# A change to a kernel

A Trainium2 kernel in raw Bass. Each change is traced through the code before it is run; then its result is given, and at the end why.

## The inputs

From the reference program:

~~~python
kernel_name = 'mk_flamingo_gated_d2_seqx_r8_fbb3c4'
~~~

The reference program's inputs, by name, type and shape:

~~~text
x: float32 [16, 128, 256]
ctx_2048: float32 [16, 128, 256]
g_xattn: float32 [2]
g_ffn: float32 [2]
L0_ffn_W_syn: float32 [1024, 256]
L0_ffn_b_syn: float32 [1024]
L0_ffn_W_out: float32 [256, 1024]
L0_ffn_b_out: float32 [256]
L0_ffn_gamma: float32 [256]
L0_ffn_beta: float32 [256]
L1_xattn_ssm_kernel: float32 [16, 256]
L1_xattn_D: float32 [16]
L1_ffn_gate_w: float32 [64, 256]
L1_ffn_w_gate_up: float32 [64, 352, 256]
L1_ffn_w_down: float32 [64, 256, 176]
L1_ffn_ws_gate_up: float32 [704, 256]
L1_ffn_ws_down: float32 [256, 352]
~~~

## The kernel

This version passes the check below. Parts that the changes do not touch are left out, as marked.

~~~python
import concourse.bass as bass
from concourse import mybir
from contextlib import ExitStack
def build(nc, x, ctxn, ctxT, ctxH, toep, gates_in, wsynT, woutT, bsyn, bout, gamma, beta, ssm_D,
          gateT, wexp, wd1, wsgu, wsd, out):
    f32, bf16, i32, u32 = mybir.dt.float32, mybir.dt.bfloat16, mybir.dt.int32, mybir.dt.uint32
    ALU = mybir.AluOpType
    ACT = mybir.ActivationFunctionType
    AX = mybir.AxisListType
    P = 128
    NT = 16
    D = 256
    N = 1024
    NH, HD = 16, 8
# ... lines 15 to 24 left out
    DENS = N * 0.1755
# ... lines 26 to 28 left out
    K = 6
# ... lines 30 to 34 left out
    CT, CE, CW = D, D + 1, D + 1 + K
# ... lines 36 to 40 left out
    ODD = 64
    TAKEN = -3e38
    LAG = 4
    xs_rows = nc.dram_tensor("xs_rows", (E * T + P, ROW), f32, kind="Internal").ap()
    rows_v = xs_rows[0:E * T, :].rearrange("(e c) d -> e c d", c=T)
    acc = [nc.dram_tensor(f"acc{i}", (T + 2 * P, D), f32, kind="Internal").ap() for i in range(2)]
    kv_rows = nc.dram_tensor("kv_rows", (NH, P, 2 * NT * NCOL), f32, kind="Internal").ap()
    co_rows = nc.dram_tensor("co_rows", (NPAIR, P, 2 * NT * NCOL), f32, kind="Internal").ap()
    x_rows = nc.dram_tensor("x_rows", (T, D), f32, kind="Internal").ap()
    with ExitStack() as ctx:
        def sb(name, shape, dt=f32):
            return ctx.enter_context(nc.sbuf_tensor(name, shape, dt))
        def sem(name):
            return ctx.enter_context(nc.semaphore(name))
# ... lines 55 to 61 stand in the diff
        qx = Z[:, 0:2 * NT * NH * WIDE].rearrange("p (l b h w) -> p l b h w", l=2, b=NT, h=NH)
        H2 = sb("H2", [P, NT, D])
        qT = sb("qT", [P, 2, NT, P])
        wt = sb("wt", [P, 4, N])
        wsyn = wt[:, 0:2, :]
        wout = wt[:, 2:4, :].rearrange("p a n -> p (a n)").rearrange("p (c d) -> p c d", c=8)
        hh = sb("hh", [P, 4, N])
        hidden, hidT = hh[:, 0:2, :], hh[:, 2:4, :]
        attn = hidT[:, 0, :].rearrange("p (a e d) -> p a e d", a=2, e=2)
        qn = hidT[:, 1, 0:512].rearrange("p (a d) -> p a d", a=2)
        vTs = hidT[:, 1, 512:1024].rearrange("p (a e s) -> p a e s", a=2, e=2)
        ctx_s = sb("ctx_s", [P, 2, D])
        ctxT_s = sb("ctxT_s", [P, 2, 2, P])
        ctxH_s = sb("ctxH_s", [P, 2, 2, NT, WIDE])
        toep_s = sb("toep_s", [P, 2, 2, P])
        tdiag = sb("tdiag", [P, 2, P])
        hs = sb("hs", [P, 2, D])
        hTs = sb("hTs", [P, 2, 2, P])
        bsyn_b = sb("bsyn_b", [P, N])
        bout_b = sb("bout_b", [P, D])
        gam_b = sb("gam_b", [P, D])
        bet_b = sb("bet_b", [P, D])
        D_b = sb("D_b", [P, NH])
        ident = sb("ident", [P, P])
        onesf = sb("onesf", [P, P])
# ... lines 87 to 100 left out
        wabs = sb("wabs", [P, 2])
        wsc = sb("wsc", [P, 2])
        wcut = sb("wcut", [P, 2])
        wneg = sb("wneg", [P, 2])
# ... lines 105 to 109 left out
        up = sb("up", [P, NT], u32); dn = sb("dn", [P, NT], u32)
# ... lines 111 to 117 left out
        H = Z[:, 12032:12032 + NT * ROW].rearrange("p (t d) -> p t d", t=NT)
        back = [b.rearrange("p (t d) -> p t d", t=NT) for b in (qT[:, :, :, :].rearrange("p l b i -> p (l b i)"), Z[:, 0:NT * D])]
# ... lines 120 to 125 left out
        xs_sb = Z[:, 4096:4096 + 8 * ROW].rearrange("p (a b d) -> p a b d", a=4, b=2)
        w_sb = Z[:, 6272:6272 + WS * (2 * GU + D)].rearrange("p (a f) -> p a f", a=WS)
        xTs = qTf.rearrange("p (u k t) -> p u k t", u=NPAIR, k=2)
        xT = xTs[:, 0:2]
        base = xTs.rearrange("p u k t -> p u (k t)")
        wtf = wt[:, :, :].rearrange("p a n -> p (a n)")
        wsgu_sb = wtf[:, 0:2 * 2 * FSH].rearrange("p (k f) -> p k f", k=2)
        wgu_sb = w_sb[:, :, 0:2 * GU].rearrange("p a (k f) -> p a k f", k=2)
        wd0_sb = w_sb[:, :, 2 * GU:2 * GU + D]
        wd1_sb = wtf[:, 1408:1408 + WS * D].rearrange("p (a d) -> p a d", a=WS)
        hidf = hidden[:, :, :].rearrange("p a n -> p (a n)")
        hid0 = hidf[:, 0:512].rearrange("p (a t) -> p a t", a=2)
        hid1 = hidf[:, 512:1024].rearrange("p (a t) -> p a t", a=2)
        hidTf = hidT[:, :, :].rearrange("p a n -> p (a n)")
        kv_sq = qTf[:, 0:4 * NT * NCOL].rearrange("p (a m b r) -> p a m b r", a=2, m=2, b=NT)
        kvb = sb("kvb", [P, 2, 2 * NT * NCOL])
# ... lines 142 to 147 stand in the diff
        wsd_sb = sb("wsd_sb", [P, 3, D])
        gate_sb = sb("gate_sb", [P, 2, E])
        tri = sb("tri", [P, P], bf16)
        trii = sb("trii", [E, E], bf16)
        ones = sb("ones", [P, P], bf16)
        iota_e = sb("iota_e", [P, E])
        iota_row = sb("iota_row", [P, E])
        pid = sb("pid", [P, 1])
        dump = sb("dump", [P, 1])
        lg = sb("lg", [P, 2, 2, E])
        top8 = sb("top8", [P, 2, 2, 8])
        idx8 = sb("idx8", [P, 2, 2, 8], u32)
        top6 = sb("top6", [P, 2, 2, 8])
        lgr = sb("lgr", [P, 2, 2, E])
# ... lines 162 to 164 left out
        e6 = sb("e6", [P, 2, 2, K])
# ... lines 166 to 171 left out
        slot = sb("slot", [P, NT, K], i32)
        wsel = sb("wsel", [P, 4, 2, K])
# ... lines 174 to 192 left out
        psum = ctx.enter_context(nc.psum_tensor("psum", [P, 8, 512], f32))
        banks = [psum[:, i, :] for i in range(8)]
# ... lines 195 to 197 left out
        junk = qT[:, :, :, :].rearrange("p l b i -> p (l b i)").bitcast(bf16).rearrange("p (t n) -> p t n", n=N)
        ajunk = hh[:, :, :].rearrange("p a n -> p (a n)").bitcast(bf16).rearrange("p (t n) -> p t n", n=N)
        x_in = [sem(f"x_in{c}") for c in range(4)]
        gates_on, small_in = sem("gates_on"), sem("small_in")
        wraw_in = sem("wraw_in")
        consts = sem("consts")
        w_ready = sem("w_ready")
        wabs_ready = sem("wabs_ready")
        ones_done = sem("ones_done")
# ... lines 207 to 216 left out
        attn_ready = sem("attn_ready")
# ... lines 218 to 270 left out
        scattered = sem("scattered")
# ... lines 272 to 288 left out
        padded = sem("padded")
# ... lines 290 to 313 left out
        def alone(eng, name):
            eng.sem_inc(tick[name], 1)
        def there(t):
            return type(t) is not int or 0 <= t < NT
        def later(t):
            return type(t) is not int or t >= 2
# ... lines 320 to 332 left out
        def _(sp):
            def load_x(c):
                sp.dma_start(X[:, 4 * c:4 * c + 4, :], x[4 * c:4 * c + 4].rearrange("b p d -> p b d")).then_inc(x_in[c], 16)
            def load_ctx(b, par):
                sp.dma_start(ctx_s[:, par, :], ctxn[b]).then_inc(ctx_in[par], 16)
                sp.dma_start(ctxT_s[:, par], ctxT[b].rearrange("(k p) s -> p k s", p=P)).then_inc(ctx_in[par], 16)
            def load_ctxH(h):
                sp.dma_start(ctxH_s[:, h % 2].rearrange("p l b i -> p (l b i)"), ctxH[h]).then_inc(ctxH_in[h % 2], 16)
            def keep_kv(h):
                sp.wait_ge(kv_ready, h + 1)
                if h < EARLY_HEADS:
                    sp.dma_start(kv_rows[h], kv_st[:, h % 3].rearrange("p m b r -> p (m b r)")).then_inc(kv_out[h % 3], 16)
                else:
                    sp.dma_start(kv_rows[h], kv_sq[:, h % 2].rearrange("p m b r -> p (m b r)")).then_inc(kvq_out[h % 2], 16)
# ... lines 347 to 355 stand in the diff
                sp.wait_ge(v_scaled, b - 1)
                load_ctx(b, b % 2)
                if b == 2:
                    load_ctxH(0)
# ... lines 360 to 365 stand in the diff
                    load_ctxH(h + 2)
            for h in range(NT - 5, NH):
                keep_kv(h)
                if h + 2 < NH:
                    load_ctxH(h + 2)
            def load_toep(h, par):
                sp.dma_start(toep_s[:, par].rearrange("p c l -> p (c l)"), toep[h]).then_inc(head_in[par], 16)
            def load_products(h, dst, done):
                if h < EARLY_HEADS:
                    sp.wait_ge(kv_out[h % 3], 16 * (h // 3) + 16)
                else:
                    sp.wait_ge(kvq_out[h % 2], 16 * ((h - EARLY_HEADS) // 2) + 16)
                sp.dma_start(dst, kv_rows[h]).then_inc(done, 16)
            def load_early(i):
                load_toep(2 * i, i % 2)
                load_products(2 * i, kvb[:, i % 2], kv_in[i % 2])
            def load_even(i):
                sp.wait_ge(co_out[i % 2], 16 * (i // 2) + 16)
                sp.dma_start(kv[:, 0].rearrange("p m b r -> p (m b r)"), co_rows[i]).then_inc(kv_in[0], 16)
# ... lines 385 to 390 stand in the diff
            sp.dma_start(wsd_sb[:, 0:2, :], wsd[0:2 * P, :].rearrange("(c p) d -> p c d", p=P)).then_inc(ws_in, 16)
            sp.dma_start(wsd_sb[0:96, 2, :], wsd[2 * P:FSH, :]).then_inc(ws_in, 16)
            for i in range(NPAIR):
                if i + 2 < NPAIR:
                    sp.wait_ge(conv_done, i + 1)
                    load_early(i + 2)
                sp.wait_ge(co_ready, i + 1)
                sp.dma_start(co_rows[i], co[i % 2]).then_inc(co_out[i % 2], 16)
                if i == NPAIR - 1:
                    sp.wait_ge(p_step, 2)
                    for a_ in acc:
                        for c in range(T // P // 8):
                            sp.dma_start(a_[8 * c * P:8 * (c + 1) * P, :].rearrange("(p r) d -> p r d", r=8),
                                           fill[:, 0:1, 0:D].to_broadcast([P, 8, D])).then_inc(filled, 16)
                        sp.dma_start(a_[T:T + 2 * P, :].rearrange("(p r) d -> p r d", r=2),
                                       fill[:, 0:1, 0:D].to_broadcast([P, 2, D])).then_inc(filled, 16)
# ... lines 407 to 440 left out
            sp.wait_ge(o3_ready, NH)
            for s in range(4):
                load_weights(s, s, w_in[s])
            sp.wait_ge(scattered, 16 * NT * K)
# ... lines 445 to 465 left out
            with sp.Fori(0, n) as b:
                for j in range(2):
                    e = sp.value_load(eb_i[0:1, 0, bass.ds(2 * b + j, 1)], min_val=0, max_val=E - 1)
                    row = sp.value_load(eb_i[0:1, 1, bass.ds(2 * b + j, 1)], min_val=0, max_val=E * T)
                    if j == 0:
                        sp.wait_ge(o_yr, 2 * b + 1)
                        alone(sp, "sp")
# ... lines 473 to 479 left out
            alone(sp, "sp")
            sp.wait_ge(o_add, 32 * n)
            alone(sp, "sp")
# ... lines 483 to 494 left out
        def _(pool):
            pool.memset(ident[:, :], 0.0)
            pool.memset(onesf[:, :], 1.0)
# ... lines 498 to 505 left out
            def pow_input(c):
                pool.wait_ge(var_ready, c + 1)
                pool.tensor_tensor(rstd[:, 4 * c:4 * c + 4], mv[:, 4 * c:4 * c + 4, 1], neghalf[:, 0:4], ALU.pow).then_inc(rstd_ready, 1)
# ... lines 509 to 522 left out
            pow_input(0)
            def pow_tile(t, ready, done):
                pool.wait_ge(ready, t + 1)
                alone(pool, "pool")
# ... lines 527 to 530 left out
                pool.tensor_tensor(out[:, :, :, 0:HD], c[:, :, :, 3:3 + HD], c[:, :, :, 3:3 + HD], ALU.mult)
                for d, at in LOWER.items():
                    pool.tensor_tensor(out[:, :, :, at - d:at + HD], c[:, :, :, 3 - d:3 + HD], c[:, :, :, 3:3 + HD + d], ALU.mult)
                pool.tensor_tensor(out[:, :, :, NCOL - 4:NCOL], c[:, :, :, 3:7], c[:, :, :, 7:11], ALU.mult).then_inc(kv_ready, 1)
            def early_products(h):
                if h < EARLY_HEADS:
                    slot_, turn_ = kv_st[:, h % 3], h // 3
                    if turn_:
                        pool.wait_ge(kv_out[h % 3], 16 * turn_)
                else:
                    slot_, turn_ = kv_sq[:, h % 2], (h - EARLY_HEADS) // 2
                    if turn_:
                        pool.wait_ge(kvq_out[h % 2], 16 * turn_)
                if turn_ == 0:
# ... lines 545 to 552 stand in the diff
                    pool.wait_ge(hs_ready, b - 1)
                    pool.tensor_tensor(H2[:, b - 2, :], hs[:, par, :], bout_b[:, :], ALU.add)
                    pool.tensor_tensor(X[:, b - 2, :], X[:, b - 2, :], bet_b[:, :], ALU.add).then_inc(h2b_done, 1)
            for b in range(1, NT + 2):
                first_blocks(b, b % 2)
                if b >= 2:
                    early_products(b - 2)
            pool.iota(fill[:, :, CT:CT + 1], pattern=[[P, 2], [0, 1]], base=T, channel_multiplier=1,
                      allow_small_or_imprecise_dtypes=True).then_inc(c_done, 1)
            pool.wait_ge(small_in, 80)
            for i in range(NPAIR):
                par, h = i % 2, 2 * i
                if i >= 2:
                    pool.wait_ge(conv_done, i - 1)
                pool.tensor_scalar(tdiag[:, par, :], ident[:, :], D_b[:, h:h + 1], None, ALU.mult).then_inc(tdiag_ready, 1)
# ... lines 568 to 578 left out
            pool.memset(H[:, :, CW + K:ROW], 0.0).then_inc(c_done, 1)
# ... lines 580 to 582 left out
                pool.tensor_tensor(rstd[:, 2 * n:2 * n + 2], mv[:, 2 * n:2 * n + 2, 1], neghalf[:, 0:2], ALU.pow).then_inc(rstd5_ready, 1)
            def scatter(t, k):
                pool.indirect_dma_start(
                    out=xs_rows[:, :],
                    out_offset=bass.IndirectOffsetOnAxis(ap=slot[:, t, k:k + 1], axis=0),
                    in_=H[:, t, :], in_offset=None).then_inc(scattered, 16)
            pow_pair(0)
            for u in range(NPAIR):
                pool.wait_ge(slots_ready, u + 1)
                for k in range(K - 1):
                    scatter(2 * u, k)
                if u + 1 < NPAIR:
                    pow_pair(u + 1)
                scatter(2 * u, K - 1)
# ... lines 597 to 603 stand in the diff
                alone(pool, "pool")
# ... lines 605 to 612 stand in the diff
                alone(pool, "pool")
                if not (first and g < 2):
                    pool.wait_ge(added[s % 2], 32 * turn)
                    alone(pool, "pool")
                for j in range(2):
                    pool.indirect_dma_start(
                        out=acc[s % 2][:, :], out_offset=bass.IndirectOffsetOnAxis(ap=toki[:, g, j:j + 1], axis=0),
                        in_=y_sb[:, s, j, :], in_offset=None, compute_op=ALU.add).then_inc(added[s % 2], 16)
            for g in range(8):
                add_rows(0, g, True)
            with pool.Fori(1, E // 8) as i:
                for g in range(8):
                    add_rows(i, g, False)
            pool.wait_ge(added[0], 32 * (E // 2))
            with pool.Fori(0, n) as b:
                for j in range(2):
                    pool.wait_ge(o_yr, 2 * b + j + 2)
                    alone(pool, "pool")
# ... lines 631 to 634 left out
                    alone(pool, "pool")
# ... lines 636 to 643 left out
        def _(pe):
            pe.wait_ge(consts, 1)
            def scores(b, par):
                pe.wait_ge(ctx_in[par], 16 * (b - par) + 32)
                pe.wait_ge(qn_ready, b + 1)
                if later(b):
                    pe.wait_ge(attn_ready, b - 1)
                for e in range(2):
                    m = pe.matmul(psum[:, par, e * D:(e + 1) * D], ctx_s[:, par, e * P:(e + 1) * P], qn[:, par, :],
                                  start=True, stop=True)
                m.then_inc(sc_done, 1)
            def mix(b, par):
                pe.wait_ge(attn_ready, b + 1)
# ... lines 657 to 659 left out
                for e in range(2):
                    m = pe.matmul(psum[:, 2, 0:D], vTs[:, par, e, :], attn[:, par, e, :], start=(e == 0), stop=(e == 1))
                m.then_inc(pv_done, 1)
            def turn(b, par):
                pe.wait_ge(hs_ready, b + 1)
                if later(b + 1):
                    pe.wait_ge(hT_ready, b)
                for k in range(2):
                    m = pe.transpose(psum[:, 3, k * P:(k + 1) * P], hs[:, par, k * P:(k + 1) * P], ident[:, :])
                m.then_inc(hT_full, 1)
            def expand(b, par):
                pe.wait_ge(hT_ready, b + 1)
                if later(b):
                    pe.wait_ge(z_ready, b - 1)
                for c in range(2):
                    for k in range(2):
                        m = pe.matmul(psum[:, 4 + 2 * par + c, :], hTs[:, par, k, :], wsyn[:, k, c * 512:(c + 1) * 512],
                                      start=(k == 0), stop=(k == 1))
                m.then_inc(z_done, 1)
# ... lines 679 to 691 stand in the diff
                    turn(b - 2, par)
            pipeline(pe, -1, NT + 2, first_blocks)
            def conv(par, first, src):
                w = 8 * NCOL
                for g in range(2):
                    r = [src[:, (16 * m_ + 8 * g) * NCOL:(16 * m_ + 8 * g + 8) * NCOL] for m_ in range(2)]
                    pe.matmul(psum[:, first + g, 0:w], tdiag[:, par, :], r[0], start=True, stop=True)
                    pe.matmul(psum[:, first + 2 + g, 0:w], toep_s[:, par, 1, :], r[0], start=True, stop=False)
                    m = pe.matmul(psum[:, first + 2 + g, 0:w], tdiag[:, par, :], r[1], start=False, stop=True)
                m.then_inc(conv_done, 1)
            def conv_even(i):
                par = i % 2
                pe.wait_ge(kv_in[par], 16 * (i // 2) + 16)
                pe.wait_ge(tdiag_ready, 2 * i + 2)
                if i >= 2:
                    pe.wait_ge(co_ready, i - 1)
                conv(par, 4 * par, kvb[:, par])
            def conv_odd(i):
                pe.wait_ge(kv_in[1], 16 * (NPAIR // 2 + i) + 16)
                pe.wait_ge(tdiag_ready, 2 * NPAIR + i + 1)
                if i:
                    pe.wait_ge(prod_done, 2 * i)
                conv(i % 2, 0, kv[:, 1].rearrange("p m b r -> p (m b r)"))
# ... lines 715 to 726 stand in the diff
                pe.wait_ge(hid_ready, b + 1)
                if later(b):
                    pe.wait_ge(hidT_ready, b - 1)
                for c in range(8):
                    m = pe.transpose(psum[:, 2 + 2 * par + c // 4, (c % 4) * P:(c % 4 + 1) * P],
                                     hidden[:, par, c * P:(c + 1) * P], ident[:, :])
                m.then_inc(hidT_full, 1)
            def project(b, par):
                pe.wait_ge(hidT_ready, b + 1)
                if later(b):
                    pe.wait_ge(var3_ready, b - 1)
                for c in range(8):
                    m = pe.matmul(psum[:, par, 0:D], hidT[:, par, c * P:(c + 1) * P], wout[:, c, :], start=(c == 0), stop=(c == 7))
                m.then_inc(o_done, 1)
            def turn_q(b, par):
# ... lines 742 to 744 left out
                for k in range(2):
                    m = pe.transpose(psum[:, 6 + par, k * P:(k + 1) * P], hs[:, par, k * P:(k + 1) * P], ident[:, :])
# ... lines 747 to 755 left out
            def x3_turn(n):
# ... lines 757 to 761 left out
                for q in range(2):
                    for l in range(2):
                        r = quarters[(2 * n + q) % 4].rearrange("p (s l t) -> p s l t", s=4, l=2)
                        for s_ in range(4):
                            m = pe.matmul(x3p[:, q * D + l * P:q * D + (l + 1) * P], r[:, s_, l], ident[:, :],
# ... lines 767 to 808 left out
            def shared_down(w):
# ... lines 810 to 812 left out
                for j in range(2):
                    for c, (f0, fw) in enumerate(FS):
                        m = pe.matmul(s_y[:, j * D:(j + 1) * D], shid[0:fw, par, c, j * P:(j + 1) * P],
# ... lines 816 to 875 left out
            def down_pair(i, s):
                pe.wait_ge(xhid_ready, WS * i + s + 2)
                for q in range(2):
                    for j in range(2):
                        pe.matmul(pY[q][:, j * D:(j + 1) * D], hid0[:, q, j * P:(j + 1) * P],
                                  wd0_sb[:, s + q, :], start=(j == 0), stop=False, skip_group_check=True)
                for j in range(2):
                    for q in range(2):
                        r = slice(ODD * q, ODD * q + F1)
                        m = pe.matmul(pY[q][:, j * D:(j + 1) * D], hid1[r, q, j * P:(j + 1) * P],
# ... lines 886 to 912 left out
            with pe.Fori(0, n) as b:
# ... lines 914 to 921 left out
                    for g in range(2):
                        for k in range(2):
                            pe.matmul(pA[j][:, g * P:(g + 1) * P], wgu_sb[:, j, k, g * P:(g + 1) * P],
                                      xT[:, j, k, 0:P], start=(k == 0), stop=(k == 1))
                    for k in range(2):
                        m = pe.matmul(pC[j][0:GU - 2 * P, 0:P], wgu_sb[:, j, k, 2 * P:GU],
                                      xT[:, j, k, 0:P], start=(k == 0), stop=(k == 1))
                    m.then_inc(o_gu, 1)
                for j in range(2):
                    pe.wait_ge(o_hid, 2 * b + j + 1)
                    pe.matmul(pY[j][:, 0:D], hid0[:, j, 0:P], wd0_sb[:, j, :], start=True, stop=False)
                    r = slice(ODD * j, ODD * j + F1)
                    pe.matmul(pY[j][:, 0:D], hid1[r, j, 0:P], wd1_sb[r, j, :], start=False, stop=True).then_inc(o_y, 1)
# ... lines 935 to 942 stand in the diff
            def soft(b, par):
                act.wait_ge(smax_ready, b + 1)
                if later(b):
                    act.wait_ge(pv_done, b - 1)
                for e in range(2):
                    m = act.activation(attn[:, par, e, :], psum[:, par, e * D:(e + 1) * D], ACT.Exp,
                                       bias=nsmax[:, par, e:e + 1], scale=1.0 / 16, accum_out=asum[:, par, e:e + 1])
                m.then_inc(attn_ready, 1)
            def evac_h(b, par):
                act.wait_ge(hT_full, b + 1)
                if later(b):
                    act.wait_ge(z_done, b - 1)
                act.activation(hTs[:, par], psum[:, 3, 0:D].rearrange("p (k c) -> p k c", k=2), ACT.Copy).then_inc(hT_ready, 1)
            def first_blocks(b, par):
                if there(b):
                    soft(b, par)
                if there(b - 2):
                    evac_h(b - 2, par)
            def first_count(t):
                act.wait_ge(z_ready, t + 1)
                if t >= 4:
                    act.wait_ge(cnt_done, t - 3)
                act.activation(ajunk[:, t % 4, :], z[:, t, :], ACT.Sign, bias=thr[:, t:t + 1], scale=-1.0,
# ... lines 966 to 972 stand in the diff
            act.wait_ge(cnt_done, NT)
            def keep_conv(i):
                par = i % 2
                act.wait_ge(conv_done, i + 1)
                if i >= 2:
                    act.wait_ge(co_out[par], 16 * (i // 2))
                for l in range(2):
                    m = act.activation(co[par][:, l * NT * NCOL:(l + 1) * NT * NCOL].rearrange("p (g n) -> p g n", g=2),
                                       psum[:, 4 * par + 2 * l:4 * par + 2 * l + 2, 0:8 * NCOL], ACT.Copy)
                m.then_inc(co_ready, 1)
            for r in range(1, ROUNDS):
                act.wait_ge(thr_ready, r + 1)
                with act.Fori(NTD, NT) as t:
                    m = act.activation(ajunk[:, t - NTD, :], z[:, t, :], ACT.Sign, bias=thr[:, bass.ds(t, 1)], scale=-1.0,
                                       accum_out=cnt[:, bass.ds(t, 1)])
# ... lines 988 to 991 left out
            def verify(t):
                if t >= NTD:
                    act.wait_ge(below_done, t - NTD + 1)
                act.activation(junk[:, t % NTD, :], z[:, t, :], ACT.Sign, bias=hib[:, t:t + 1], scale=-BIG,
                               accum_out=below[:, t:t + 1]).then_inc(below_done, 1)
# ... lines 997 to 1000 left out
            def evac_hidden(b, par):
# ... lines 1002 to 1004 left out
                act.activation(hidT[:, par, :].rearrange("p (a n) -> p a n", a=2), psum[:, 2 + 2 * par:4 + 2 * par, :],
                               ACT.Copy).then_inc(hidT_ready, 1)
            def evac_q(b, par):
                act.wait_ge(qT_full, b + 1)
                q = psum[:, 6 + par, 0:D].rearrange("p (l h j) -> p l h j", l=2, j=HD)
# ... lines 1010 to 1021 left out
            def normalise(u):
                act.wait_ge(shift_ready, u + 1)
                for t in range(2 * u, 2 * u + 2):
                    m = act.activation(H[:, t, 0:D], X[:, t, :], ACT.Identity, bias=shift[:, t:t + 1], scale=rstd[:, t:t + 1])
# ... lines 1026 to 1029 left out
            def exponents(u):
                par = u % 2
                act.wait_ge(negmax_ready, u + 1)
                for q in range(2):
                    act.activation(e64[:, par, q], lg[:, par, q], ACT.Exp, bias=negmax[:, par, q:q + 1],
                                   accum_out=sum64[:, par, q:q + 1])
                    m = act.activation(e6[:, par, q], top8[:, par, q, 0:K], ACT.Exp, bias=negmax[:, par, q:q + 1])
# ... lines 1037 to 1094 left out
        def _(dve):
            v = {"at": 0, "k": 0}
            def link(ins):
                v["k"] += 1
                ins.then_inc(v_step, 1)
                dve.wait_ge(v_step, v["at"] + v["k"])
# ... lines 1101 to 1112 left out
            def moments(src, t, signal):
                alone(dve, "dve")
                link(dve.bn_stats(stats[:, 0, :], src))
                alone(dve, "dve")
                link(dve.bn_aggr(mvt[:, 0, :], stats[:, 0, :]))
                dve.tensor_tensor(mv[:, t, :], mvt[:, 0, :], eps2[:, :], ALU.add).then_inc(signal, 1)
            def input_moments(c):
                dve.wait_ge(x_in[c], 16)
                alone(dve, "dve")
                run(4 * c, 4 * c + 4, lambda t: dve.bn_stats(stats[:, t, :], X[:, t, :]))
                alone(dve, "dve")
                for t in range(4 * c, 4 * c + 4):
                    m = dve.bn_aggr(mvt[:, t, :], stats[:, t, :])
                link(m)
                dve.tensor_tensor(mv[:, 4 * c:4 * c + 4, :], mvt[:, 4 * c:4 * c + 4, :], eps2[:, None, :].to_broadcast([P, 4, 2]),
                                  ALU.add).then_inc(var_ready, 1)
            dve.wait_ge(consts, 1)
            input_moments(0)
            def gated():
                dve.wait_ge(small_in, 80)
# ... lines 1133 to 1153 stand in the diff
                if type(b) is int and b % 4 == 0 and b < NT - 3:
                    dve.wait_ge(rstd_ready, b // 4 + 1)
                if later(b):
                    dve.wait_ge(sc_done, b - 1)
                dve.tensor_scalar(qn[:, par, :], X[:, b, :], mv[:, b, 0:1], rstd[:, bass.ds(b, 1)], ALU.subtract, ALU.mult).then_inc(qn_ready, 1)
            def highest(b, par):
                dve.wait_ge(sc_done, b + 1)
                link(dve.tensor_reduce(smax[:, :], psum[:, par, :].rearrange("p (e d) -> p e d", e=2), AX.X, ALU.max))
                dve.tensor_scalar(nsmax[:, par, :], smax[:, :], -1.0 / 16, None, ALU.mult).then_inc(smax_ready, 1)
            def scale_v(b, par):
                dve.wait_ge(attn_ready, b + 1)
                dve.wait_ge(ctx_in[par], 16 * (b - par) + 32)
                link(dve.reciprocal(rsum[:, :], asum[:, par, :]))
                for e in range(2):
                    m = dve.tensor_scalar(vTs[:, par, e, :], ctxT_s[:, par, e, :], rsum[:, e:e + 1], None, ALU.mult)
                m.then_inc(v_scaled, 1)
            def add1(b, par):
                dve.wait_ge(pv_done, b + 1)
                m = dve.scalar_tensor_tensor(X[:, b, :], psum[:, 2, 0:D], tg[:, 0:1], X[:, b, :], ALU.mult, ALU.add)
                m.then_inc(x1_done, 1)
                dve.wait_ge(x1_done, b + 1)
                moments(X[:, b, :], b, var2_ready)
            def norm_h(b, par):
                dve.wait_ge(rstd2_ready, b + 1)
                if later(b):
                    dve.wait_ge(hT_full, b - 1)
                    dve.wait_ge(h2b_done, b - 1)
                dve.tensor_scalar(hs[:, par, :], X[:, b, :], mv[:, b, 0:1], rstd[:, bass.ds(b, 1)], ALU.subtract, ALU.mult).then_inc(hs_ready, 1)
            def keep_z(b, par):
                dve.wait_ge(z_done, b + 1)
                if type(b) is int and b == NT - 5:
                    for a in range(3):
                        dve.wait_ge(kv_out[a], 16 * (EARLY_HEADS // 3))
# ... lines 1187 to 1200 stand in the diff
                    add1(b - 1, 1 - par)
                if there(b - 4):
                    keep_z(b - 4, par)
                if there(b):
                    scale_v(b, par)
                if early == 5:
# ... lines 1207 to 1217 stand in the diff
                for b in range(first, EARLY):
                    body(b, b % 2)
                def pair(i):
                    body(2 * i, 0)
                    body(2 * i + 1, 1)
                tiles(EARLY // 2, LATE // 2, per, pair)
                for b in range(LATE, last + 1):
                    body(b, b % 2)
            dve_pipeline(-2, NT + 3, 8, first_blocks)
            dve.wait_ge(z_ready, NT)
            def count(t, at):
                return dve.tensor_scalar(junk[:, t, :], z[:, t, :], at[:, bass.ds(t, 1)], 0.0, ALU.is_ge, ALU.add,
                                         accum_out=cnt[:, bass.ds(t, 1)])
            for a in range(2):
                dve.wait_ge(kvq_out[a], 16 * ((NH - EARLY_HEADS) // 2))
            for r in range(ROUNDS):
                by_act = slice(0, NT) if r == 0 else slice(NTD, NT)
# ... lines 1235 to 1240 left out
                link(dve.tensor_scalar(cnt[:, by_act], cnt[:, by_act], -0.5, N / 2.0, ALU.mult, ALU.add))
# ... lines 1242 to 1276 left out
            def counts():
                dve.wait_ge(below_done, NT)
                link(dve.tensor_scalar(chi[:, :], below[:, :], -0.5, N / 2.0, ALU.mult, ALU.add))
# ... lines 1280 to 1282 left out
            def verdict():
                link(dve.tensor_tensor(t3[:, :], m9[:, :, 1], m9[:, :, 0], ALU.is_equal))
                link(dve.tensor_tensor(t2[:, :], t2[:, :], t3[:, :], ALU.subtract))
                link(dve.tensor_reduce(bad[:, :], t2[:, :], AX.X, ALU.min))
                dve.tensor_scalar(bad[:, :], bad[:, :], -1.0, 1.0, ALU.mult, ALU.add).then_inc(bad_ready, 1)
            mask_tile(0)
            for t in range(NT):
                if t + 1 < NT:
                    mask_tile(t + 1)
                if t == NT - 2:
                    counts()
                dve.wait_ge(masked, t + 1)
                alone(dve, "dve")
                dve.max(m9[:, t, 1:9], hh[:, t % 4, :]).then_inc(max_done, 1)
            dve.wait_ge(max_done, NT)
            verdict()
# ... lines 1299 to 1305 stand in the diff
                with dve.Fori(0, NT) as t:
                    steps = 2 * ((TOPK - 1) // 8) + 3
                    k = 1
                    dve.tensor_copy(hidden[:, 0, :], z[:, t, :]).then_inc(p_step, 1)
                    dve.wait_ge(p_step, 2 + t * steps + k)
                    for q in range((TOPK - 1) // 8):
                        alone(dve, "dve")
                        dve.max(m8[:, 0, :], hidden[:, 0, :]).then_inc(p_step, 1)
                        k += 1
                        dve.wait_ge(p_step, 2 + t * steps + k)
                        alone(dve, "dve")
                        dve.match_replace(hidden[:, 0, :], m8[:, 0, :], hidden[:, 0, :], -3e38).then_inc(p_step, 1)
                        k += 1
                        dve.wait_ge(p_step, 2 + t * steps + k)
                    alone(dve, "dve")
                    dve.max(m8[:, 0, :], hidden[:, 0, :]).then_inc(p_step, 1)
# ... lines 1322 to 1328 left out
            def make_hidden(b, par):
                if later(b):
                    dve.wait_ge(hidT_full, b - 1)
                dve.scalar_tensor_tensor(hidden[:, par, :], z[:, b, :], thr[:, bass.ds(b, 1)], z[:, b, :], ALU.is_ge, ALU.mult).then_inc(hid_ready, 1)
            def residual(b, par):
                dve.wait_ge(o_done, b + 1)
                dve.wait_ge(h2b_done, b + 1)
                link(dve.scalar_tensor_tensor(H2[:, b, :], psum[:, par, 0:D], wsc[:, 1:2], H2[:, b, :], ALU.mult, ALU.add))
                moments(H2[:, b, :], b, var3_ready)
            def add2(b):
                dve.wait_ge(rstd3_ready, b + 1)
                link(dve.scalar_tensor_tensor(H2[:, b, :], H2[:, b, :], mv[:, b, 0:1], gam_b[:, :], ALU.subtract, ALU.mult))
# ... lines 1341 to 1357 left out
            def diag(i):
                dve.wait_ge(head_in[i % 2], 16 * (NPAIR // 2 + i // 2) + 16)
                dve.wait_ge(conv_done, NPAIR + max(i - 1, 0))
                dve.scalar_tensor_tensor(tdiag[:, i % 2, :], ident[:, :], D_b[:, 2 * i + 1:2 * i + 2], toep_s[:, i % 2, 0, :], ALU.mult, ALU.add).then_inc(tdiag_ready, 1)
            def times_q(h):
                if h % 2:
                    dve.wait_ge(conv_done, NPAIR + h // 2 + 1)
                    Y = psum[:, 0:4, 0:8 * NCOL].rearrange("p g (b r) -> p g b r", r=NCOL)
# ... lines 1366 to 1383 left out
            def x3_add(n):
                dve.wait_ge(x_in[n // 2], 32)
                dve.wait_ge(o3T_done, n + 1)
                for q in range(2):
                    t = 2 * n + q
                    dve.scalar_tensor_tensor(X[:, t, :], x3p[:, q * D:(q + 1) * D], tg[:, 2:3], X[:, t, :], ALU.mult, ALU.add).then_inc(x3_done, 1)
            def x3_stats(n):
                dve.wait_ge(x3_done, 2 * n + 2)
                for t in range(2 * n, 2 * n + 2):
                    alone(dve, "dve")
                    dve.bn_stats(stats[:, t, :], X[:, t, :]).then_inc(stats_done, 1)
            def x3_moments(n):
                dve.wait_ge(stats_done, 2 * n + 2)
                alone(dve, "dve")
# ... lines 1398 to 1406 left out
            def choose(u):
                par = u % 2
                dve.wait_ge(lg_ready, u + 1)
                alone(dve, "dve")
# ... lines 1411 to 1415 left out
                link(dve.tensor_copy(top6[:, par, :, 0:K], top8[:, par, :, 0:K]))
                alone(dve, "dve")
# ... lines 1418 to 1420 left out
                dve.tensor_copy(H[:, 2 * u:2 * u + 2, CE:CE + K], idx8[:, par, :, 0:K])
            def weight_rows(u):
                par = u % 2
                dve.wait_ge(exp_done, u + 1)
                link(dve.tensor_reduce(den[:, :, 0], e6[:, par], AX.X, ALU.add))
                link(dve.scalar_tensor_tensor(den[:, :, 1], sum64[:, par], 1e-20, den[:, :, 0], ALU.mult, ALU.add))
                link(dve.reciprocal(den[:, :, 0], den[:, :, 1]))
                dve.scalar_tensor_tensor(H[:, 2 * u:2 * u + 2, CW:CW + K], e6[:, par], tg[:, 3:4],
                                         den[:, :, 0:1].to_broadcast([P, 2, K]), ALU.mult, ALU.mult)
            def place(u):
# ... lines 1431 to 1437 left out
                alone(dve, "dve")
                dve.max(slotf[:, 0, :], posr[:, 0, :])
                link(dve.max(slotf[:, 1, :], posr[:, 1, :]))
                dve.tensor_scalar(slot[:, 2 * u:2 * u + 2, :], slotf[:, :, 0:K], -1.0, None, ALU.add).then_inc(slots_ready, 1)
# ... lines 1442 to 1491 left out
            link(dve.tensor_scalar(ov_w[:, 0, :], pT[1][:, 0:E], pid[:, 0:1], 0.0, ALU.is_le, ALU.add, accum_out=ov_s[:, 0:1]))
            link(dve.tensor_scalar(ov_s[:, 1:2], ov_s[:, 0:1], float(E - 1), None, ALU.min))
            link(dve.scalar_tensor_tensor(ov_w[:, 1, :], iota_e[:, :], ov_s[:, 1:2], ov_c[:, 0, :], ALU.is_equal, ALU.mult, accum_out=ov_s[:, 2:3]))
            link(dve.scalar_tensor_tensor(ov_w[:, 2, :], iota_e[:, :], ov_s[:, 1:2], ov_c[:, 1, :], ALU.is_equal, ALU.mult, accum_out=ov_s[:, 3:4]))
# ... lines 1496 to 1521 left out
            with dve.Fori(0, n) as b:
                dve.tensor_copy(gcol[:, :], gidx[:, bass.ds(2 * b, 2)]).then_inc(gcol_ready, 1)
                dve.wait_ge(padded, 32 * b + 32)
                alone(dve, "dve")
            def weights(i, g):
                e, s = 8 * i + g, g % 4
                dve.wait_ge(xs_in[s], 16 * (2 * i + g // 4) + 16)
                for j in range(2):
                    dve.scalar_tensor_tensor(wsel[:, s, j, :], xs_sb[:, s, j, CE:CE + K], iota_e[:, bass.ds(e, 1)],
                                             xs_sb[:, s, j, CW:CW + K], ALU.is_equal, ALU.mult, accum_out=wtok[:, g, j:j + 1])
# ... lines 1532 to 1539 left out
            def weigh(i, g, first):
# ... lines 1541 to 1545 left out
                for j in range(2):
                    m = dve.tensor_scalar(y_sb[:, s, j, :], pY[par][:, j * D:(j + 1) * D], wtok[:, g, j:j + 1], None, ALU.mult)
# ... lines 1548 to 1569 left out
            with dve.Fori(0, n) as b:
                dve.tensor_copy(ovcol[:, :], rows_f[:, 2, bass.ds(2 * b, 2)]).then_inc(o_col, 1)
                dve.wait_ge(o_col, b + 1)
                for j in range(2):
                    dve.wait_ge(o_x[j], 16 * b + 16)
                    dve.wait_ge(o_free, b + 1)
                    alone(dve, "dve")
                    dve.scalar_tensor_tensor(wsel[:, j, 0, :], xs_sb[:, j, 0, CE:CE + K], ovcol[:, j:j + 1],
                                             xs_sb[:, j, 0, CW:CW + K], ALU.is_equal, ALU.mult, accum_out=wtok[:, j, 0:1])
# ... lines 1579 to 1583 left out
                for j in range(2):
                    dve.wait_ge(o_tok, 2 * b + j + 1)
                    dve.wait_ge(o_y, 2 * b + j + 1)
                    dve.tensor_scalar(y_sb[:, j, 0, :], pY[j][:, 0:D], wtok[:, j, 0:1], None, ALU.mult).then_inc(o_yr, 1)
# ... lines 1588 to 1596 left out
def kernel(**inputs):
# ... lines 1598 to 1615 left out
    arrays = {
# ... lines 1617 to 1622 left out
        "wsynT": a["L0_ffn_W_syn"].T,
        "woutT": a["L0_ffn_W_out"].T,
        "bsyn": a["L0_ffn_b_syn"],
        "bout": a["L0_ffn_b_out"],
        "gamma": a["L0_ffn_gamma"],
        "beta": a["L0_ffn_beta"],
        "ssm_D": a["L1_xattn_D"],
# ... lines 1630 to 1642 left out
~~~

## The check

Each version is built for the chip and then run in the instruction-level simulator with its race detector on. The run must end, and the outputs must be finite and agree with the reference within bounds. A version can fail by a data race, a semaphore race, a deadlock, NaN or inf, wrong values, a read of memory that it has not written, or a refusal by the build. The simulator fills memory that was never written with NaN and refuses most reads of bytes that still belong to an earlier tile.

## Change 1, to the kernel above

~~~diff
--- before.py
+++ after.py
@@ -55,7 +55,6 @@
         X = sb("X", [P, NT, D])
         Z = sb("Z", [P, NT * N])
         z = Z[:, :].rearrange("p (t n) -> p t n", n=N)
-        wraw = Z[:, 0:4 * N].rearrange("p (a n) -> p a n", a=4)
         prods = Z[:, 9920:9920 + 2048]
         kv = Z[:, 7168:7168 + 4 * NT * NCOL].rearrange("p (a m b r) -> p a m b r", a=2, m=2, b=NT)
         kv_st = Z[:, 12256:12256 + 6 * NT * NCOL].rearrange("p (a m b r) -> p a m b r", a=3, m=2, b=NT)
@@ -142,6 +141,7 @@
         co_1 = sb("co_1", [P, 2 * NT * NCOL])
         co = [wtf[:, 0:2 * NT * NCOL], co_1[:, :]]
         kvbf = kvb[:, :, :].rearrange("p a n -> p (a n)")
+        wraw = [Z[:, 0:2 * N].rearrange("p (a n) -> p a n", a=2), kvbf[:, 0:2 * N].rearrange("p (a n) -> p a n", a=2)]
         quarters = [hidTf[:, 0:1024], hidTf[:, 1024:2048], kvbf[:, 0:1024], kvbf[:, 1024:2048]]
         y_sb = hidTf.rearrange("p (a b d) -> p a b d", a=4, b=2)
         fill = sb("fill", [P, 2, ROW])
@@ -347,9 +347,7 @@
             load_x(0)
             load_ctx(0, 0)
             load_ctx(1, 1)
-            sp.dma_start(wraw[:, 0:2, :], wsynT.rearrange("(k p) n -> p k n", p=P)).then_inc(wraw_in, 16)
-            sp.dma_start(wraw[:, 2:4, :].rearrange("p a n -> p (a n)").rearrange("p (c d) -> p c d", c=8),
-                         woutT.rearrange("(c p) d -> p c d", p=P)).then_inc(wraw_in, 16)
+            sp.dma_start(wraw[0], wsynT.rearrange("(k p) n -> p k n", p=P)).then_inc(wraw_in, 16)
             load_x(1)
             for b in range(2, NT):
                 sp.wait_ge(sc_done, b - 1)
@@ -360,6 +358,9 @@
                     load_ctxH(1)
                 if b in (2, 3):
                     load_x(b)
+                if b == 8:
+                    sp.dma_start(kvbf[:, 0:2 * N].rearrange("p (c d) -> p c d", c=8),
+                                 woutT.rearrange("(c p) d -> p c d", p=P)).then_inc(wraw_in, 16)
                 h = b - 5
                 if h >= 0:
                     keep_kv(h)
@@ -385,6 +386,7 @@
             def load_odd(i):
                 load_toep(2 * i + 1, i % 2)
                 load_products(2 * i + 1, kv[:, 1].rearrange("p m b r -> p (m b r)"), kv_in[1])
+            sp.wait_ge(w_ready, 2)
             load_early(0)
             load_early(1)
             sp.dma_start(gate_sb[:, :, :], gateT).then_inc(gate_in, 16)
@@ -545,8 +547,8 @@
                     pool.memset(slot_[:, :, :, 29:30], 0.0)
                 products(h, slot_)
             def first_blocks(b, par):
-                if b in (1, 4, 5):
-                    pow_input({1: 1, 4: 2, 5: 3}[b])
+                if b in (2, 4, 5):
+                    pow_input({2: 1, 4: 2, 5: 3}[b])
                 if there(b - 1):
                     pow_tile(b - 1, var2_ready, rstd2_ready)
                 if there(b - 2):
@@ -597,7 +599,6 @@
                 for k in range(K):
                     scatter(2 * u + 1, k)
             pool.wait_ge(ov_ready, 1)
-            pool.wait_ge(scattered, 16 * NT * K)
             n = pool.value_load(nov_i[0:1, 0:1], min_val=1, max_val=MAXB // 2)
             with pool.Fori(0, n) as b:
                 pool.wait_ge(gcol_ready, b + 1)
@@ -605,8 +606,6 @@
                 for j in range(2):
                     pool.indirect_dma_start(out=xs_rows[:, :], out_offset=bass.IndirectOffsetOnAxis(ap=gcol[:, j:j + 1], axis=0),
                                             in_=fill[:, j, :], in_offset=None).then_inc(padded, 16)
-                    pool.wait_ge(padded, 32 * b + 16 * j + 16)
-                    alone(pool, "pool")
             def add_rows(i, g, first):
                 e, s, turn = 8 * i + g, g % 4, 4 * i + g // 2
                 pool.wait_ge(y_ready, e + 1)
@@ -679,13 +678,17 @@
             def first_blocks(b, par):
                 if type(b) is int and b == 3:
                     pe.wait_ge(w_ready, 1)
+                if type(b) is int and b == NT + 1:
+                    pe.wait_ge(attn_ready, NT)
+                    pe.wait_ge(wabs_ready, 2)
+                    pe.matmul(psum[:, 1, 0:1], onesf[:, :], wabs[:, 1:2], start=True, stop=True).then_inc(ones_done, 1)
                 if there(b - 3):
                     expand(b - 3, 1 - par)
                 if there(b + 1):
                     scores(b + 1, 1 - par)
                 if type(b) is int and b == 1:
                     pe.wait_ge(wabs_ready, 1)
-                    pe.matmul(psum[:, 7, 0:2], onesf[:, :], wabs[:, :], start=True, stop=True).then_inc(ones_done, 1)
+                    pe.matmul(psum[:, 7, 0:1], onesf[:, :], wabs[:, 0:1], start=True, stop=True).then_inc(ones_done, 1)
                 if there(b):
                     mix(b, par)
                 if there(b - 2):
@@ -715,12 +718,12 @@
             pe.wait_ge(attn_ready, NT)
             pe.wait_ge(x1_done, NT)
             pe.wait_ge(hT_ready, NT)
+            pe.wait_ge(w_ready, 2)
             conv_even(0)
             pe.wait_ge(z_ready, NT)
             for i in range(1, NPAIR):
                 conv_even(i)
             pe.wait_ge(co_ready, NPAIR)
-            pe.wait_ge(w_ready, 2)
             pe.wait_ge(bad_ready, 1)
             pe.matmul(psum[:, 0, 0:1], onesf[:, :], bad[:, :], start=True, stop=True).then_inc(ones_done, 1)
             def turn_hidden(b, par):
@@ -935,8 +938,8 @@
         @block.scalar
         def _(act):
             act.dma_start(gates[:, :], bc(gates_in, 4)).then_inc(gates_on, 16)
-            for dst, src, n in ((bsyn_b, bsyn, N), (bout_b, bout, D), (gam_b, gamma, D),
-                                (bet_b, beta, D), (D_b, ssm_D, NH)):
+            for dst, src, n in ((gam_b, gamma, D), (bet_b, beta, D), (bout_b, bout, D), (D_b, ssm_D, NH),
+                                (bsyn_b, bsyn, N)):
                 act.dma_start(dst[:, :], bc(src, n)).then_inc(small_in, 16)
             act.wait_ge(gates_on, 16)
             act.activation(tg[:, :], gates[:, :], ACT.Tanh).then_inc(tg_ready, 1)
@@ -966,7 +969,11 @@
                                accum_out=cnt[:, t:t + 1]).then_inc(cnt_done, 1)
             for b in range(NT + 5):
                 first_blocks(b, b % 2)
+                if b == 0:
+                    act.wait_ge(wraw_in, 16)
+                    act.activation(hidden[:, :, :], wraw[0], ACT.Abs, accum_out=wabs[:, 0:1]).then_inc(wabs_ready, 1)
                 if b == 5:
+                    act.wait_ge(wabs_ready, 1)
                     act.wait_ge(thr_ready, 1)
                 if b >= 5:
                     first_count(b - 5)
@@ -1133,21 +1140,22 @@
                 dve.wait_ge(tg_ready, 1)
                 dve.tensor_scalar(gam_b[:, :], gam_b[:, :], tg[:, 1:2], None, ALU.mult)
                 dve.tensor_scalar(bet_b[:, :], bet_b[:, :], tg[:, 1:2], None, ALU.mult)
-            def weight_sums():
-                dve.wait_ge(wraw_in, 32)
-                dve.tensor_reduce(wabs[:, 0:1], wraw[:, 0:2, :], AX.XY, ALU.add, apply_absolute_value=True)
-                dve.tensor_reduce(wabs[:, 1:2], wraw[:, 2:4, :], AX.XY, ALU.add, apply_absolute_value=True).then_inc(wabs_ready, 1)
-            def weight_scales():
-                dve.wait_ge(ones_done, 1)
-                link(dve.tensor_scalar(wsc[:, :], psum[:, 7, 0:2], 1.0 / (D * N), None, ALU.mult))
-                link(dve.tensor_scalar(wcut[:, :], wsc[:, :], 1e-8, 0.5, ALU.add, ALU.mult))
-                link(dve.tensor_scalar(wneg[:, :], wcut[:, :], -1.0, None, ALU.mult))
+            def weight_scale(w, total):
+                dve.wait_ge(ones_done, w + 1)
+                c = slice(w, w + 1)
+                link(dve.tensor_scalar(wsc[:, c], total, 1.0 / (D * N), None, ALU.mult))
+                link(dve.tensor_scalar(wcut[:, c], wsc[:, c], 1e-8, 0.5, ALU.add, ALU.mult))
+                link(dve.tensor_scalar(wneg[:, c], wcut[:, c], -1.0, None, ALU.mult))
+            def first_point():
                 link(dve.tensor_scalar(spread[:, 0:1], wsc[:, 0:1], SIG, None, ALU.mult))
                 dve.tensor_scalar(spread[:, 1:2], spread[:, 0:1], 1.0 / DENS, None, ALU.mult)
                 link(dve.memset(thr[:, :], 1.2817))
                 dve.tensor_scalar(thr[:, :], thr[:, :], spread[:, 0:1], None, ALU.mult).then_inc(thr_ready, 1)
+            def out_weight_sums():
+                dve.wait_ge(wraw_in, 32)
+                dve.tensor_reduce(wabs[:, 1:2], wraw[1], AX.XY, ALU.add, apply_absolute_value=True).then_inc(wabs_ready, 1)
             def ternary(w):
-                raw, signs = wraw[:, 2 * w:2 * w + 2, :], wt[:, 2 * w:2 * w + 2, :]
+                raw, signs = wraw[w], wt[:, 2 * w:2 * w + 2, :]
                 link(dve.tensor_scalar(signs, raw, wneg[:, w:w + 1], None, ALU.is_lt))
                 dve.scalar_tensor_tensor(signs, raw, wcut[:, w:w + 1], signs, ALU.is_gt, ALU.subtract).then_inc(w_ready, 1)
             def query(b, par):
@@ -1187,14 +1195,12 @@
                 dve.scalar_tensor_tensor(z[:, b, :].rearrange("p (a n) -> p a n", a=2), psum[:, 4 + 2 * par:6 + 2 * par, :], wsc[:, 0:1],
                                          bsyn_b[:, :].rearrange("p (a n) -> p a n", a=2), ALU.mult, ALU.add).then_inc(z_ready, 1)
             def first_blocks(b, par):
-                early = b if type(b) is int else NT
-                if early == 1:
+                early = b if type(b) is int else -9
+                if early == 2:
                     input_moments(1)
                     gated()
                 if early in (4, 5):
                     input_moments(early - 2)
-                if early == 5:
-                    ternary(1)
                 if there(b):
                     highest(b, par)
                 if there(b - 1):
@@ -1207,11 +1213,16 @@
                     dve.wait_ge(rstd_ready, 4)
                 if there(b + 2):
                     query(b + 2, par)
-                if early == 0:
-                    weight_sums()
                 if early == 1:
-                    weight_scales()
+                    weight_scale(0, psum[:, 7, 0:1])
                     ternary(0)
+                if early == 3:
+                    first_point()
+                if early == NT:
+                    out_weight_sums()
+                if early == NT + 1:
+                    weight_scale(1, psum[:, 1, 0:1])
+                    ternary(1)
                 if there(b - 2):
                     norm_h(b - 2, par)
             def dve_pipeline(first, last, per, body):
@@ -1299,7 +1310,7 @@
             link(dve.tensor_tensor(m9s[:, :, :], iota9[:, None, :].to_broadcast([P, NT, 9]), t1[:, :, None].to_broadcast([P, NT, 9]), ALU.is_equal))
             link(dve.tensor_tensor(m9s[:, :, :], m9s[:, :, :], m9[:, :, :], ALU.mult))
             link(dve.tensor_reduce(thr[:, :], m9s[:, :, :], AX.X, ALU.add))
-            dve.wait_ge(ones_done, 2)
+            dve.wait_ge(ones_done, 3)
             link(dve.tensor_copy(bad_i[:, :], psum[:, 0, 0:1]))
             n_bad = dve.value_load(bad_i[0:1, 0:1], min_val=0, max_val=P)
             with dve.If(n_bad > 0):
~~~

### Trace

1. The hunks, in order.
 - `wraw` loses its Z view. It becomes a list: `wraw[0]` is Z[0:2048], `wraw[1]` is `kvbf[:, 0:2048]`.
 - SP loads only W_syn early. W_out is loaded at b == 8 into kvb, still on `wraw_in`.
 - SP waits `w_ready` 2 before `load_early(0)`.
 - Pool: `pow_input(1)` moves from b = 1 to b = 2.
 - Pool drops `scattered` before padding, and the per-DMA `padded` waits with their `alone`.
 - PE: `ones_done` splits into a column-0 matmul (bank 7, b = 1) and a column-1 matmul (bank 1, b = 17). The `w_ready` 2 wait moves before `conv_even(0)`.
 - ACT: the small loads are reordered, and an Abs with `accum_out` into wabs[:, 0:1] is added at b = 0.
 - DVE: the scale, sum and ternary work is split over b = 1, 3, 16, 17. `input_moments(1)` and `gated` move to b = 2. The last `ones_done` wait becomes 3.

2. Does kvb hold 2048 floats, and who else owns it? kv starts at 7168 and prods at 9920, a gap of 2752 = 64·43, which fits NCOL = 43. kvb is then 2·2·16·43 = 2752 floats, and `quarters` already slices it to 2048. The next printed writer is `load_early`, behind `sp.wait_ge(w_ready, 2)`. That count is reached after `ternary(1)` has read the raw weights. The load as (c d) and the read as (a n) cover the same contiguous 2048 elements, and `wout` views the signs as c = 8 again. Closed.

3. Can a `wraw_in` wait be met by the wrong DMA? ACT waits 16 at b = 0, and DVE waits 32. The second DMA is issued after `sc_done` 7, hence after scores(6), which waits `attn_ready` 5. That needs soft(4), which follows the Abs in ACT's queue. So 16 can only be the W_syn load. DVE takes the full 32. `ternary(0)` has no wait of its own, but `ones_done` 1 comes from PE after `wabs_ready` 1, which follows ACT's wait.

4. `wabs_ready` now has two incrementers, ACT then DVE. PE's wait for 1 at b = 1 and ACT's at b = 5 both precede DVE's increment at b = 16: DVE's scale_v(15) needs soft(15), which is after ACT's b = 5 wait, and `sc_done` 16 puts PE past b = 1. PE's wait for 2 needs both. No ambiguity remains.

5. Abs writes `hidden`, which is hh[0:2], and `ajunk` covers hh. At b = 5 ACT waits `wabs_ready` 1 before the first count. attn, qn and vTs lie in hh[2:4], disjoint. The accumulator output adds fp32 results along the free dimension, as the Trainium skill's page on ScalarE activation tables states, so one [P,1] sum covers the 2048 elements. wsc is divided by D·N as before.

6. First DVE trips. At b = 0, highest(0) runs, then ACT does soft(0) and the Abs; DVE's query(2) comes after scale_v(0), hence after soft(0). At b = 1, scale_v(1) precedes `weight_scale(0)`. PE b = 1 runs scores(2), which needs `qn_ready` 3 (query(2), already issued), then the bank-7 matmul. No cycle. PE's expand(0) at b = 3 waits `w_ready` 1; expand(1) reuses bank 7 only after that.

7. DVE b = 2: `input_moments(1)` brings `var_ready` to 2, and query(4) waits `rstd_ready` 2. Pool b = 1 does only pow_tile(0), fed by add1(0) in DVE b = 1. Pool b = 2 starts with `pow_input(1)`, so it arrives. `gated` at b = 2 precedes norm_h(0), and Pool's reads of bet_b and bout_b wait `hs_ready` 1. keep_z(0) at b = 4 reads bsyn_b after `small_in` 80. ACT waits `thr_ready` at b = 5, and `first_point` runs at b = 3.

8. Does `early` fire inside runtime loops? The non-int value is now −9, which no test matches; under NT the new b = 16 case would have fired there. Trips 16 and 17 must be Python ints, since `there()` returns True for a register and highest(16) would overrun.

9. Last trips. DVE b = 16 needs `wraw_in` 32, reduces wraw[1] and raises `wabs_ready` to 2, then does norm_h(14). PE b = 16 turn(14) waits `hs_ready` 15. PE b = 17 waits `attn_ready` 16 and `wabs_ready` 2, then writes bank 1. DVE b = 17 needs keep_z(13), from PE's expand(13) at b = 16, then `ones_done` 2, `ternary(1)`, norm_h(15). PE's turn(15) comes after its matmul. No circular wait.

10. Bank 1 at b = 17: its last scores were b = 15. DVE's highest(15) precedes soft(15), and `attn_ready` 16 covers ACT's read. The next writer of bank 1 is conv_even(0), banks 0–3, after `w_ready` 2, which follows `weight_scale(1)`. The Trainium skill's PSUM page makes a shared bank and quadrant a collision for two engines; these accesses are ordered.

11. Does SP's new wait starve anyone? It stands after all `keep_kv` calls. DVE's keep_z(11) needs `kv_out` from those earlier calls only. Pool's early_products(15) waits `hs_ready` 16, issued after `ternary(1)`, and SP's keep_kv(15) merely follows. No loop.

12. Padding. Could `gcol` be overwritten under a DMA? DVE rewrites it only after `padded` 32b+32, and Pool's next trip needs `gcol_ready` b+2. The full total is awaited, so two DMAs sharing the semaphore are safe: the Trainium skill's DMA page says only the full count means landed, and 32b+32 is full for both. Readers: SP still waits `scattered` 16·NT·K itself, and DVE still waits `padded`. The wait by which the overflow loads see the pads is on left-out lines.

13. Can the two padding DMAs, or a pad and a scatter, write the same row? Scatter slots are occupied rows and pads go past the counts. The 96 scatters already run unordered on the same queue into `xs_rows[:, :]`, so a whole-tensor view is not what counts. A shared spill row (the `dump` column, P extra rows) could be named by both j = 0 and j = 1, and fill's two halves carry different token ids. The skill orders no two DMAs on one queue. The lines forming `gidx` are left out, so a collision cannot be shown.

14. `ones_done` totals 3: PE at b = 1, at b = 17 and for `bad`; DVE's last wait is 3. Every moved read has its ordering wait. The riskiest new access is the W_out load into kvb, closed by `sp.wait_ge(w_ready, 2)`. The one open doubt is the unordered pair of padding writes to spill rows, which would be a data race. The forecast is a pass.

Verdict before the run: it passes the check (chance of passing: 66 in 100).

### Result

The version failed with a data race.

~~~text
RaceCondition: Single-core race (core 0)
WRITE(xs_rows) without proper synchronization with prior op WRITE(xs_rows) that updates padded to 16, but this WRITE only waited on padded >= 0. Both are SDMA packets (numbered per (queue, engine) ring, over the whole run, in the order their producers registered them): prior is packet #96 on SWDGE queue 0 (qPoolDynamic) engine 0; current is packet #97 on SWDGE queue 0 (qPoolDynamic) engine 0: same ring (engine 0), but no packet from #96 up to (not including) #97 carries DMB or WB, and a bit on the later packet itself orders nothing before it. Remedy: DMB or WB on the earlier packet (or one bet [cut]
Prior Instruction I-1481 :  PL DMACopy out=[dt.float32@xs_rows_set:[[272, 131200], [1, 272]]] in=[dt.float32@fill_set:[[544, 128], [1, 272]], dt.int32@gcol_set:[[2, 128], [1, 1]], R[Pool_last_index_1479]] queue=qPoolDynamic mode=Copy oob_is_err=True cce_op=AluOpType.bypass single_packet=False ant_dge_precooked=False  update:S[padded]+=16
Current Instruction I-1484 :  PL DMACopy out=[dt.float32@xs_rows_set:[[272, 131200], [1, 272]]] in=[dt.float32@fill_set+272:[[544, 128], [1, 272]], dt.int32@gcol_set+1:[[2, 128], [1, 1]], R[Pool_last_index_1482]] queue=qPoolDynamic mode=Copy oob_is_err=True cce_op=AluOpType.bypass single_packet=False ant_dge_precooked=False  update:S[padded]+=16
~~~

## Trying a fix

Step 13 names it: packet #97 (I-1484, `gcol+1`) writes `xs_rows` unordered after #96 (I-1481), having waited only for `padded` >= 0. The deleted in-loop wait set it off. A repair can await the j = 0 pad's full 16 before j = 1; DVE's handshake already orders trips.

~~~diff
--- before.py
+++ after.py
@@ -607,4 +607,7 @@
                     pool.indirect_dma_start(out=xs_rows[:, :], out_offset=bass.IndirectOffsetOnAxis(ap=gcol[:, j:j + 1], axis=0),
                                             in_=fill[:, j, :], in_offset=None).then_inc(padded, 16)
+                    if j == 0:
+                        pool.wait_ge(padded, 32 * b + 16)
+                        alone(pool, "pool")
             def add_rows(i, g, first):
                 e, s, turn = 8 * i + g, g % 4, 4 * i + g // 2
~~~

The wait for `32 * b + 16` orders each trip's second pad after its first. DVE waits for `32 * b + 32` before the next `gcol_ready`, so the following trip is ordered too, and no later increment can fill either count. The remaining risk is a pad that meets a scatter, since the `scattered` wait stays dropped; packet #96 was not reported against any scatter. A later fault, hidden until now, could also appear. Chance of passing: 77 in 100.

The patched version passed the check.

The run confirms that one wait between the two pads of a trip ends the report, and that the check passes with the `scattered` wait still dropped. The patch cures the fault in the order of events. It gives up the overlap of those two pads and keeps the rest of the change, and no other printed line needs mending. The patched version was not run on a chip. Whether a pad can name a scatter's row, or is ordered after the scatters by another wait, rests on left-out lines; only the passing check speaks for that part.

## Why change 1 failed

Two DMAs that write one tensor from the same queue are not ordered by that queue. A later packet's write comes after an earlier packet's read in the same ring, but not after its write. The message reports the missing order for a single ring, and the Trainium skill's page on DMA agrees: the kernel orders such a pair by waiting for the first DMA's full completion count. Before the change, the wait inside the `j` loop supplied that order.

On a chip the outcome is unclear. It is harmed only if both DMAs name the same row, and the lines that fill `gidx` are left out.

The trace in hindsight. Step 13 met the exact pair and set aside the whole-tensor view with "The 96 scatters already run unordered on the same queue into `xs_rows[:, :]`, so a whole-tensor view is not what counts". The scatters do pass unordered, but that says nothing about whether the two pads, which the earlier code separated by a wait of their own, name one row. The step raised that case itself and left it at "a collision cannot be shown", which is no ground for a pass. It also stated that the skill orders no two DMAs on one queue, and the diff removed the only line ordering these two. Both facts pointed to a failure.

Step 12 is right that 32b+32 is a full count. DVE's wait for it protects `gcol` and orders one trip's pads before the next trip's, but it cannot order the two writes of one trip. The message gives the same whole-tensor pattern for both DMAs and names no row.

Step 14 called the W_out load the riskiest new access, though step 13 had already found an unordered pair of writes. It named that pair as the one open doubt, "which would be a data race", and still forecast a pass; that forecast was the false step.

To carry over. When a change removes the semaphore wait between two DMAs that write one tensor, even from the same queue, and no other wait orders them, count the pair as a race unless the two are shown to write distinct bytes, for indirect DMAs by their indices; other unordered scatters into that tensor are no evidence against it.
